# A change to a kernel

A Trainium2 kernel in raw Bass. Each change is traced through the code before it is run; then its result is given, and at the end why.

## The inputs

From the reference program:

~~~python
kernel_name = 'mk_gps_d2_gnn_r16_e1eab3'
~~~

The reference program's inputs, by name, type and shape:

~~~text
x: float32 [3125, 256]
src: int32 [50000]
dst: int32 [50000]
edge_weight: float32 [50000]
L0_gnn_W1: float32 [256, 256]
L0_gnn_b1: float32 [256]
L0_gnn_W2: float32 [256, 256]
L0_gnn_b2: float32 [256]
L0_mix_w_qkv: float32 [768, 256, 5]
L0_mix_bn_gamma: float32 [768]
L0_mix_bn_beta: float32 [768]
L0_mix_w_dw: float32 [768, 1, 5]
L0_mix_w_pw: float32 [768, 32, 1]
L0_mix_w_res: float32 [256, 512, 1]
L0_mix_b_res: float32 [256]
L0_ffn_Wr: float32 [256, 8]
L0_ffn_br: float32 [8]
L0_ffn_W1: float32 [8, 256, 512]
L0_ffn_b1: float32 [8, 512]
L0_ffn_W2: float32 [8, 512, 256]
L0_ffn_b2: float32 [8, 256]
L0_ffn_gamma: float32 [256]
L0_ffn_beta: float32 [256]
L1_gnn_W1: float32 [256, 1024]
L1_gnn_b1: float32 [1024]
L1_gnn_W2: float32 [1024, 256]
L1_gnn_b2: float32 [256]
L1_mix_kln_weight: float32 [8, 1, 32]
L1_mix_kln_bias: float32 [8, 1, 32]
L1_mix_vln_weight: float32 [8, 1, 32]
L1_mix_vln_bias: float32 [8, 1, 32]
L1_ffn_gate_w: float32 [256, 16]
L1_ffn_gate_b: float32 [16]
L1_ffn_w1: float32 [16, 256, 512]
L1_ffn_b1: float32 [16, 512]
L1_ffn_w2: float32 [16, 512, 256]
L1_ffn_b2: float32 [16, 256]
L1_ffn_gamma: float32 [256]
L1_ffn_beta: float32 [256]
~~~

## The kernel

This version passes the check below. Parts that the changes do not touch are left out, as marked.

~~~python
import math
from contextlib import ExitStack
import numpy as np
import concourse.bass as bass
from concourse import mybir
F32 = mybir.dt.float32
I32 = mybir.dt.int32
U32 = mybir.dt.uint32
BF16 = mybir.dt.bfloat16
ALU = mybir.AluOpType
ACT = mybir.ActivationFunctionType
AX = mybir.AxisListType
ds = bass.ds
P = 128
N = 3125
D = 256
KD = D // P
E = 50000
U = 5
T = -(-N // P)
NP = T * P
NI = T // U
TAIL = N - (T - 1) * P
assert T % U == 0
C = 4
GE = C * P
B = 4
G = -(-E // (GE * B)) * B
GB = G // B
W = 96
MAXR = -(-N // W)
NA = NP + P
BIG = 16384.0
CH = U * P
HALF = CH // 2
NCH = NP // CH
TD = 3 * D
KQ = TD // P
# ... lines 39 to 41 left out
TOPK = 2
TILES1 = (TOPK * N + E1 * (P - 1)) // P
PAIRS = -(-TILES1 // 2)
SLOTS = 2 * PAIRS * P
HC = 32
HEADS = D // HC
CAPACITY = float(math.ceil(N * 1.25 / E0))
NORMS = ("l0", "f0", "f0z", "l1", "f1", "f1z")
MAXNORM = float(np.float32(1.0 - 1e-5))
ATANH_MAX = math.atanh(MAXNORM)
TINY = 1e-30
class Asked:
    def __init__(self, engine, asked, answered):
        self.engine, self.asked, self.answered, self.n = engine, asked, answered, 0
    def ask(self, instruction):
        self.n += 1
        instruction.then_inc(self.asked, 1)
        self.engine.wait_ge(self.answered, self.n)
    def take(self):
        self.n += 1
        self.engine.wait_ge(self.asked, self.n)
    def give(self, instruction):
        instruction.then_inc(self.answered, 1)
class Chain:
    def __init__(self, engine, semaphore):
        self.engine, self.semaphore = engine, semaphore
        self.before, self.n, self.base = 0, 0, None
    def __call__(self, instruction):
        instruction.then_inc(self.semaphore, 1)
        self.n += 1
        at = self.before + self.n
        self.engine.wait_ge(self.semaphore, at if self.base is None else self.base + at)
    def enter(self, i, per):
        self.before, self.n, self.per, self.base = self.before + self.n, 0, per, i * per
    def leave(self, times):
        assert self.n == self.per, (self.n, self.per)
        self.before, self.n, self.base = self.before + self.per * times, 0, None
def kernel_body(nc, A, out):
    with ExitStack() as ctx:
        def sb(name, shape, dt=F32):
            return ctx.enter_context(nc.sbuf_tensor(name, shape, dt))
        semaphores = {}
        def S(name):
            if name not in semaphores:
                semaphores[name] = ctx.enter_context(nc.semaphore(name))
            return semaphores[name]
        X = sb("X", [P, T, D])
        big = sb("big", [P, KD * NP + (KD + 1) * NA])
        XNT = big[:, 0:KD * NP].rearrange("p (k n) -> p k n", k=KD)
        ACC = big[:, KD * NP:KD * NP + (KD + 1) * NA].rearrange("p (k n) -> p k n", k=KD + 1)
        MB = sb("MB", [P, T, D])
        ident = sb("ident", [P, P])
        iota = sb("iota", [P, W])
        ones = sb("ones", [P, P])
        zeros = sb("zeros", [P, P])
        ones16 = sb("ones16", [P, P], BF16)
        blockones = sb("blockones", [P, P])
        before = sb("before", [P, P])
        pcol = sb("pcol", [P, 2])
        tables = sb("tables", [P, 4, (G + 1) * C])
        def table(k):
            return tables[:, k, :].rearrange("p (g c) -> p g c", c=C)
        idx = table(0).bitcast(I32)
# ... lines 105 to 108 left out
        base = sb("base", [1, G], I32)
        rounds = sb("rounds", [1, 1], I32)
        farthest = sb("farthest", [1, 1])
        idxs = sb("idxs", [P, U, C], I32)
        st = sb("st", [P, T, 6])
        mv = sb("mv", [P, T, 2])
        rs = sb("rs", [P, T])
        nm = sb("nm", [P, T])
        sc = sb("sc", [P, 8, T])
        valid = sb("valid", [P, T])
        dinvc = sb("dinvc", [P, T])
        NWORK = 20640
        work = sb("work", [P, NWORK])
        PS = ctx.enter_context(nc.psum_tensor("PS", [P, 8, 512], F32))
        xn_dram = nc.dram_tensor("xn_table", (NP, D), F32).ap()
        xe_dram = nc.dram_tensor("expert_rows", (SLOTS + TOPK * P, D), F32).ap()
        xs_dram = nc.dram_tensor("xs_table", (NP, D), F32).ap()
        def areas(*sizes, start=0):
            at, found = start, []
            for n in sizes:
                found.append(work[:, at:at + n])
                at += n
            assert at <= NWORK, at
            return found
        def v3(ap, b):
            return ap.rearrange("p (a b) -> p a b", b=b)
# ... lines 135 to 138 left out
        GATHER = B * C * D + 3 * C * W
        xb = v3(gflat[:, 0:U * D], D)
# ... lines 141 to 168 left out
        gb0 = v3(gb0_, D)
        wr = v3(f0r_[:, 0:KD * E0], E0)
        r0 = v3(f0r_[:, KD * E0:KD * E0 + 10 * E0], E0)
        ysum = f0r_[:, 120:122]
# ... lines 173 to 193 left out
        NTILE = 2 * PAIRS
# ... lines 195 to 211 left out
        gb1 = v3(gb1_, D)
        block = ctx.enter_context(nc.Block())
        def stage_end(eng, k):
            eng.drain().then_inc(S("stages"), 1)
            eng.wait_ge(S("stages"), 5 * k)
        def col(ap, t):
            return ap[:, ds(t, 1)]
        def tile_of(ap, t):
            return ap[:, ds(t, 1), :].rearrange("p a b -> p (a b)")
        def row(ap):
            return ap.rearrange("(a n) -> a n", a=1)
        full_groups, last_group = E // GE, E % GE
        def tiles_stats(src, i):
            for u in range(U):
                ins = nc.vector.bn_stats(tile_of(st, i * U + u), tile_of(src, i * U + u))
            return ins
        def ln_stats(v, ch, root, eps):
            for t in range(T):
                ins = nc.vector.bn_aggr(mv[:, t, :], st[:, t, :])
            ch(ins)
            root.ask(nc.vector.tensor_scalar(rs[:, :], mv[:, :, 1], eps, None, ALU.add))
            ch(nc.vector.reciprocal(rs[:, :], rs[:, :]))
            ch(nc.vector.scalar_tensor_tensor(out=nm[:, :], in0=mv[:, :, 0], scalar=-1.0, in1=rs[:, :],
                                              op0=ALU.mult, op1=ALU.mult))
        def root_of(fn, ap, scale=1.0):
            fn.take()
            fn.give(nc.scalar.activation(ap, ap, ACT.Sqrt, scale=scale))
        def ln_tiles_dve(v, s, scaled=None, extra=None):
            with v.Fori(0, NI) as i:
                for u in range(U):
                    t = i * U + u
                    v.wait_ge(S(s + "_tp"), t + 1)
                    nc.vector.tensor_scalar(xb[:, u, :], tile_of(X, t), col(rs, t), col(nm, t),
                                            ALU.mult, ALU.add).then_inc(S(s + "_xb"), 1)
                    if scaled is not None:
                        v.wait_ge(S(s + "_xb"), t + 1)
                        nc.vector.tensor_scalar(hb[:, u, :], xb[:, u, :], col(scaled, t), None,
                                                ALU.mult).then_inc(S(s + "_hb"), 1)
                if extra is not None:
                    for u in range(U):
                        extra(i, u, i * U + u)
        def ln_tiles_pe(pe, s, scaled=False, after=None):
            nc.tensor.sem_inc(S(s + "_tp"), U)
            with pe.Fori(0, NI) as i:
                for u in range(U):
                    t = i * U + u
                    pe.wait_ge(S(s + "_xb"), t + 1)
                    pe.wait_ge(S(s + "_free"), t + 1)
                    for k in range(KD):
                        ins = nc.tensor.transpose(PS[:, u, k * P:(k + 1) * P], xb[:, u, k * P:(k + 1) * P], ident[:, :])
                    if scaled:
                        pe.wait_ge(S(s + "_hb"), t + 1)
                        for k in range(KD):
                            ins = nc.tensor.transpose(PS[:, u, D + k * P:D + (k + 1) * P],
                                                      hb[:, u, k * P:(k + 1) * P], ident[:, :])
                        for m in range(KD):
                            nc.tensor.matmul(PS[:, 5 + m, 0:D], hb[:, u, m * P:(m + 1) * P], hb[:, u, :],
                                             start=False, stop=False, skip_group_check=True)
                            ins = nc.tensor.matmul(PS[:, 7, m:m + 1], hb[:, u, m * P:(m + 1) * P], ones[:, 0:1],
                                                   start=False, stop=False, skip_group_check=True)
                    ins.then_inc(S(s + "_tp"), 1)
                if after is not None:
                    for u in range(U):
                        after(i, u, i * U + u)
        def ln_tiles_act(act, s, table=None, scaled=False, free=None):
            nc.scalar.sem_inc(S(s + "_free"), U)
            if table is None:
                act.wait_ge(S("norms"), NORMS.index(s) + 1)
            with act.Fori(0, NI) as i:
                for u in range(U):
                    t = i * U + u
                    a, b = (rs, nm) if table is None else table
                    nc.scalar.activation(tile_of(MB, t), tile_of(X, t), ACT.Identity, bias=col(b, t),
                                         scale=col(a, t)).then_inc(S(s + "_mb"), 1)
                for u in range(U):
                    t = i * U + u
                    act.wait_ge(S(s + "_tp"), t + 1 + U)
                    ins = nc.scalar.activation(XNT[:, :, ds(t * P, P)], v3(PS[:, u, 0:D], P), ACT.Copy)
                    if scaled:
                        ins = nc.scalar.activation(H0T[:, :, ds(t * P, P)], v3(PS[:, u, D:2 * D], P), ACT.Copy)
                    ins.then_inc(S(s + "_free"), 1)
        def table_store(sp, s, dram):
            with sp.Fori(0, NI) as i:
                sp.wait_ge(S(s + "_mb"), i * U + U)
                sp.dma_start(dram.rearrange("(t p) d -> p t d", p=P)[:, ds(i * U, U), :],
                             MB[:, ds(i * U, U), :]).then_inc(S(s + "_table"), 16)
            sp.wait_ge(S(s + "_table"), 16 * NI)
        def gather_pool(pool, s, dram, r, b):
            for q in range(B):
                n = r * G + b * B + q
                nxt = (q + 1) % B
                pool.wait_ge(S(f"{s}_rows{nxt}"), (r * GB + b + (q + 1) // B) * (16 * C))
                nc.gpsimd.tensor_copy(idxs[:, nxt, :], tile_of(idx, b * B + q + 1)).then_inc(S(s + "_idxs"), 1)
                pool.wait_ge(S(s + "_sum"), n + 1)
                pool.wait_ge(S(s + "_idxs"), n + r + 1)
                nc.gpsimd.sem_inc(S("idxs_seen"), 1)
# ... lines 308 to 312 left out
        def first_indices(pool, s, r):
            if not isinstance(r, int):
                pool.wait_ge(S(s + "_idxs"), r * (G + 1))
                pool.sem_inc(S("idxs_seen"), 1)
            nc.gpsimd.tensor_copy(idxs[:, 0, :], tile_of(idx, 0)).then_inc(S(s + "_idxs"), 1)
        def gather_pe(pe, s, r, b, q, degrees):
            n = r * G + b * B + q
# ... lines 320 to 332 left out
        def windows(s, g, h, weighted):
            for j in range(C):
                at = rel[:, ds(g, 1), j:j + 1].rearrange("p a c -> p (a c)")
                wt_j = ewt[:, ds(g, 1), j:j + 1].rearrange("p a c -> p (a c)")
                if weighted:
                    nc.vector.tensor_scalar(oh16[:, h, j, :], iota[:, :], at, None, ALU.is_equal)
                    ins = nc.vector.tensor_scalar(oh[:, h, j, :], iota[:, :], at, wt_j, ALU.is_equal, ALU.mult)
                else:
                    ins = nc.vector.tensor_scalar(oh[:, h, j, :], iota[:, :], at, None, ALU.is_equal)
            ins.then_inc(S(s + "_oh"), 1)
        def gather_dve(v, s, r, b, q, weighted, step=None):
            g = b * B + q
            planes = KD + 1 if weighted else KD
            windows(s, g + 1, (q + 1) % 2, weighted)
            if step:
                step(b, q)
            v.wait_ge(S(s + "_sum"), r * G + g + 1 + B)
            start = v.value_load(base[0:1, ds(g, 1)], min_val=0, max_val=N)
            into = ACC[:, 0:planes, ds(start, W)]
            nc.vector.tensor_tensor(into, into, v3(PS[:, 5 + q % 2, 0:planes * W], W), ALU.add)\
                .then_inc(S(s + "_added"), 1)
            v.wait_ge(S(s + "_added"), r * G + g + 1 + 2)
        def next_round(v, s, r):
            nc.vector.tensor_scalar(rel[:, 0:G, :], rel[:, 0:G, :], -float(W), None, ALU.add)\
                .then_inc(S(s + "_round"), 1)
            nc.vector.tensor_scalar(base[:, :], base[:, :], float(W), float(N), ALU.add, ALU.min)\
                .then_inc(S(s + "_round"), 1)
            v.wait_ge(S(s + "_round"), r * 2 + 2)
        def gather_pool_all(pool, s, dram):
            first_indices(pool, s, 0)
            with pool.Fori(0, GB) as b:
                gather_pool(pool, s, dram, 0, b)
            more = pool.value_load(rounds[0:1, 0:1], min_val=1, max_val=MAXR)
            with pool.If(more > 1):
                with pool.Fori(1, more) as r:
                    first_indices(pool, s, r)
                    with pool.Fori(0, GB) as b:
                        gather_pool(pool, s, dram, r, b)
        def gather_pe_all(pe, s, degrees, step):
            nc.tensor.sem_inc(S(s + "_sum"), B)
            with pe.Fori(0, GB) as b:
                for q in range(B):
                    gather_pe(pe, s, 0, b, q, degrees)
                    step(b, q)
            more = pe.value_load(rounds[0:1, 0:1], min_val=1, max_val=MAXR)
            with pe.If(more > 1):
                with pe.Fori(1, more) as r:
                    with pe.Fori(0, GB) as b:
                        for q in range(B):
                            gather_pe(pe, s, r, b, q, degrees)
# ... lines 383 to 397 left out
        def slot(u):
            return PS[:, u % 4, 0:D]
        def slot_free(t, u):
            return t + 1 + {0: 4, 4: 1}.get(u, 0)
        def bank(u):
            return PS[:, u, 0:D]
        def up_pe(pe, s, c, weights, rhs, at0, units):
            for m, w in enumerate(weights):
                for h in range(2):
                    n = m * 2 + h
                    pe.wait_ge(S(s + "_upfree"), at0 + n + 1)
                    for k in range(KD):
                        ins = nc.tensor.matmul(PS[:, 4 + n % 4, 0:HALF], w[k], rhs(k, c * CH + h * HALF),
                                               start=k == 0, stop=k == KD - 1)
                    ins.then_inc(S(s + "_up"), 1)
        def up_act(act, s, c, units, at0, func, bias, into):
            for m in range(units // 2):
                for h in range(2):
                    n = m * 2 + h
                    act.wait_ge(S(s + "_up"), at0 + n + 1)
                    nc.scalar.activation(into(m)[:, h * HALF:(h + 1) * HALF], PS[:, 4 + n % 4, 0:HALF], func,
                                         bias=bias(m)).then_inc(S(s + "_upfree"), 1)
        def epilogue_act(act, s):
            act.wait_ge(S("norms"), NORMS.index(s) + 1)
            with act.Fori(0, NI) as i:
                for u in range(U):
                    t = i * U + u
                    nc.scalar.activation(tile_of(MB, t), tile_of(MB, t), ACT.Identity, bias=col(nm, t),
                                         scale=col(rs, t)).then_inc(S("mbn"), 1)
        def epilogue_dve(v, ch, s, gb, last):
            with v.Fori(0, NI) as i:
                ch.enter(i, 3)
                v.wait_ge(S("mbn"), i * U + U + (T if last else 0))
                mb = MB[:, ds(i * U, U), :]
                xx = X[:, ds(i * U, U), :]
                ch(nc.vector.tensor_tensor(mb, mb, gb[:, 0:1, :].to_broadcast((P, U, D)), ALU.mult))
                if last:
                    ch(nc.vector.tensor_tensor(mb, mb, gb[:, 1:2, :].to_broadcast((P, U, D)), ALU.add))
                ch(nc.vector.tensor_tensor(xx, xx, mb, ALU.add))
                if last:
                    v.sem_inc(S("x_final"), 1)
                else:
                    ch(tiles_stats(X, i))
            ch.leave(NI)
        @block.sync
        def _(sp):
            def load(dst, src, name):
                sp.dma_start(dst, src).then_inc(S(name), 16)
# ... lines 446 to 529 left out
        def _(pool):
# ... lines 531 to 546 left out
            pool.wait_ge(S("consts"), 6)
            nc.gpsimd.memset(ones[:, :], 1.0).then_inc(S("consts"), 1)
            nc.gpsimd.memset(zeros[:, :], 0.0).then_inc(S("consts"), 1)
            nc.gpsimd.memset(ones16[:, :], 1.0).then_inc(S("consts"), 1)
            nc.gpsimd.iota(iota[:, :], pattern=[[1, W]], base=0, channel_multiplier=0,
# ... lines 552 to 556 left out
            nc.gpsimd.affine_select(out=before[:, :], in_=before[:, :], compare_op=ALU.is_ge, fill=0.0,
                                    base=-1, pattern=[[1, P]], channel_multiplier=-1).then_inc(S("consts"), 1)
            nc.gpsimd.memset(rel[:, :, :], -1.0).then_inc(S("consts"), 1)
            nc.gpsimd.memset(ewt[:, :, :], 0.0).then_inc(S("consts"), 1)
            nc.gpsimd.memset(idx[:, G, :], 0).then_inc(S("consts"), 1)
            nc.gpsimd.memset(ACC[:, :, :], 0.0).then_inc(S("consts"), 1)
            nc.gpsimd.memset(H0T[:, :, NP:NP + P], 0.0).then_inc(S("consts"), 1)
            stage_end(pool, 1)
            stage_end(pool, 2)
            gather_pool_all(pool, "g0", xn_dram)
            stage_end(pool, 3)
            stage_end(pool, 4)
            nc.gpsimd.memset(ACC[:, 0:KD, :], 0.0)
            pool.wait_ge(S("w_f0n"), 32)
            pool.wait_ge(S("f0_free"), T + U)
            pool.wait_ge(S("f0_xb"), T)
            with pool.Fori(0, NI) as i:
                xx = X[:, ds(i * U, U), :]
                nc.gpsimd.tensor_tensor(xx, xx, gb0[:, 1:2, :].to_broadcast((P, U, D)), ALU.add)\
                    .then_inc(S("x_beta"), 1)
            stage_end(pool, 5)
            stage_end(pool, 6)
            gather_pool_all(pool, "g1", xs_dram)
            stage_end(pool, 7)
            stage_end(pool, 8)
            stage_end(pool, 9)
            pool.wait_ge(S("f1_slots"), 1)
            pool.wait_ge(S("slots_zero"), 16 * KD)
            for t in range(T):
                if t >= U:
                    pool.wait_ge(S(f"f1_rows{t % U}"), t // U * 16 * TOPK)
                for k in range(TOPK):
                    nc.gpsimd.indirect_dma_start(
                        out=xe_dram, out_offset=bass.IndirectOffsetOnAxis(ap=slots[:, k, t:t + 1], axis=0),
                        in_=MB[:, t, :], in_offset=None).then_inc(S(f"f1_rows{t % U}"), 16)
            for u in range(U):
                pool.wait_ge(S(f"f1_rows{u}"), NI * 16 * TOPK)
            nc.gpsimd.sem_inc(S("f1_scattered"), 1)
            nc.gpsimd.sem_inc(S("f1_ys_free"), 2)
# ... lines 596 to 598 left out
                    pool.sem_inc(S("idxs_seen"), 1)
# ... lines 600 to 613 left out
                    pool.sem_inc(S("idxs_seen"), 1)
# ... lines 615 to 620 left out
        def _(act):
# ... lines 622 to 628 left out
            ln_tiles_act(act, "l0", scaled=True)
# ... lines 630 to 633 left out
            def mixer_relu(t):
                act.wait_ge(S("mix_conv"), t + 1)
                act.wait_ge(S("mix_hh"), t + 1)
                for j in range(KQ):
                    nc.scalar.activation(hh[:, 2 + j, :], PS[:, j // 4, (j % 4) * P:(j % 4 + 1) * P], ACT.Relu,
                                         bias=bnt[:, j:j + 1], scale=bns[:, j:j + 1]).then_inc(S("mix_h"), 1)
                act.wait_ge(S("mix_h"), t * KQ + KQ)
                nc.scalar.activation(hsq, hh[:, 2:8, :], ACT.Square)
# ... lines 642 to 656 left out
                act.sem_inc(S("act_seen"), 1)
# ... lines 658 to 674 left out
            with act.Fori(0, NI) as i:
# ... lines 676 to 680 left out
                for u in range(U):
                    t = i * U + u
                    act.wait_ge(S("n0_y"), t + 1)
                    nc.scalar.activation(hb[:, u, :], tile_of(MB, t), ACT.Square,
                                         accum_out=col(sc[:, 1, :], t)).then_inc(S("n0_ss"), 1)
            root_of(fn, sc[:, 1, :])
            stage_end(act, 4)
            root_of(fn, rs[:, :])
            ln_tiles_act(act, "f0")
# ... lines 690 to 692 left out
                fn.give(nc.scalar.activation(r0[0:1, 2, 0:n], r0[0:1, 1, 0:n], ACT.Exp))
            nc.scalar.sem_inc(S("f0_upfree"), 4)
            act.wait_ge(S("w_f0"), 16 * 8)
            with act.Fori(0, NCH) as c:
                act.wait_ge(S("f0_dn"), c * U + U)
                for e in range(TOPK):
                    up_act(act, "f0", c, 8, c * 16 + 8 * e, ACT.Gelu,
                           lambda m: f0b1_[:, 4 * e + m:4 * e + m + 1], lambda m: f0h[:, e, m, :])
            root_of(fn, rs[:, :])
            epilogue_act(act, "f0z")
            stage_end(act, 5)
            root_of(fn, dinvc[:, :])
            root_of(fn, rs[:, :])
            act.wait_ge(S("norms"), NORMS.index("l1") + 1)
            ln_tiles_act(act, "l1", table=(sc[:, 0, :], sc[:, 1, :]))
            stage_end(act, 6)
            for c in range(-(-T // 4)):
# ... lines 710 to 727 left out
            ln_tiles_act(act, "f1")
# ... lines 729 to 732 left out
            def copy_xt(n, k):
                act.wait_ge(S("f1_tx"), n + 1 + 2)
                nc.scalar.activation(xt[:, k, :, :], v3(PS[:, k, 0:D], P), ACT.Copy).then_inc(S("f1_xt"), 1)
# ... lines 736 to 745 left out
                for k in range(2):
                    copy_xt(i * 2 + 2 + k, k)
            stage_end(act, 10)
            root_of(fn, rs[:, :])
            epilogue_act(act, "f1z")
        @block.tensor
        def _(pe):
            pe.wait_ge(S("consts"), 18)
# ... lines 754 to 759 left out
            nc.tensor.transpose(PS[0:1, 3, 0:G], gb2[:, 0:1], ident[0:G, 0:G])
            nc.tensor.transpose(PS[0:1, 3, P:P + G], gb2[:, 1:2], ident[0:G, 0:G]).then_inc(S("tab_t"), 1)
            stage_end(pe, 1)
            for m in range(KD):
# ... lines 764 to 766 left out
            ln_tiles_pe(pe, "l0", scaled=True)
            for m in range(KD):
                nc.tensor.matmul(PS[:, 5 + m, 0:P], zeros[:, :], ident[:, :], start=False, stop=True, skip_group_check=True)
            nc.tensor.matmul(PS[:, 7, 0:KD], zeros[:, :], ident[:, 0:KD], start=False, stop=True,
                             skip_group_check=True).then_inc(S("gram"), 1)
            pe.wait_ge(S("w_conv"), 16 * 3)
            pe.wait_ge(S("gram_sb"), 2)
# ... lines 774 to 791 left out
            def mixer_conv(t):
                for j in range(KQ):
                    for k in range(KD):
                        ins = nc.tensor.matmul(PS[:, j // 4, (j % 4) * P:(j % 4 + 1) * P],
                                               wc[:, k, j * P:(j + 1) * P], H0T[:, k, ds(t * P, P)],
                                               start=k == 0, stop=k == KD - 1)
                ins.then_inc(S("mix_conv"), 1)
# ... lines 799 to 847 left out
                    ins.then_inc(S("n0_mm"), 1)
            stage_end(pe, 4)
            ln_tiles_pe(pe, "f0")
            pe.wait_ge(S("f0_ysum"), 1)
            pe.wait_ge(S("w_router"), 32)
            for k in range(KD):
                ins = nc.tensor.matmul(PS[0:1, 5, 0:E0], ysum[:, k:k + 1], wr[:, k, :], start=k == 0, stop=k == KD - 1)
            ins.then_inc(S("route_mm"), 1)
            pe.wait_ge(S("routed"), 1)
            nc.tensor.matmul(PS[:, 3, 0:TOPK], ones[0:1, :], r0[0:1, 8, 0:TOPK], start=True, stop=True)\
                .then_inc(S("route_mm"), 1)
            nc.tensor.sem_inc(S("f0_dn"), U)
            pe.wait_ge(S("w_f0"), 16 * 8)
# ... lines 861 to 875 left out
            ln_tiles_pe(pe, "l1")
# ... lines 877 to 889 left out
            def mixer1_pe(t, q):
                if q == 3:
                    pe.wait_ge(S("m1_z"), t + 1)
                    for m in range(KD):
                        nc.tensor.matmul(PS[:, 0, m * P:(m + 1) * P], zb[:, m * P:(m + 1) * P], zb[:, m * P:(m + 1) * P],
                                         start=False, stop=False, skip_group_check=True)
                        nc.tensor.matmul(PS[:, 2, m:m + 1], zb[:, m * P:(m + 1) * P], ones[:, 0:1],
                                         start=False, stop=False, skip_group_check=True)
                    nc.tensor.matmul(PS[:, 1, 0:D], ones[:, :], zb[:, 0:D],
                                     start=False, stop=False, skip_group_check=True).then_inc(S("m1_mm"), 1)
# ... lines 900 to 924 left out
            def gate_pe(i, u, t):
                pe.wait_ge(S("f1_stg"), t + 1)
                ins = nc.tensor.matmul(PS[:, u, D:D + E1], ones[0:1, :], grow_[0:1, :], start=True, stop=False)
                for k in range(KD):
                    ins = nc.tensor.matmul(PS[:, u, D:D + E1], stg2[:, u, k, :], gate[:, k, :],
                                           start=False, stop=k == KD - 1)
                ins.then_inc(S("f1_gate"), 1)
            ln_tiles_pe(pe, "f1", after=gate_pe)
# ... lines 933 to 938 left out
            def transpose_x(n, k):
                pe.wait_ge(S(f"f1_xs{k}"), 16 + (n - k) * 8)
                for m in range(KD):
                    ins = nc.tensor.transpose(PS[:, k, m * P:(m + 1) * P], xs[:, k, m * P:(m + 1) * P], ident[:, :])
                ins.then_inc(S("f1_tx"), 1)
# ... lines 944 to 973 left out
        def _(v):
# ... lines 975 to 1016 left out
            ch(nc.vector.scalar_tensor_tensor(out=lo, in0=lo, scalar=1.0, in1=fac, op0=ALU.add, op1=ALU.subtract))
            ch(nc.vector.scalar_tensor_tensor(out=lo, in0=n, scalar=0.05, in1=lo, op0=ALU.is_lt, op1=ALU.mult))
            ch(nc.vector.tensor_tensor(fac, fac, lo, ALU.add))
            v.sem_inc(S("norms"), 1)
            stage_end(v, 1)
            ln_tiles_dve(v, "l0", scaled=fac)
            v.wait_ge(S("gram"), 1)
# ... lines 1024 to 1097 left out
            with v.Fori(0, NI) as i:
# ... lines 1099 to 1104 left out
                for u in range(U):
                    t = i * U + u
                    v.wait_ge(S("n0_mm"), t + 1 + U)
                    nc.vector.tensor_copy(tile_of(MB, t), bank(u)).then_inc(S("n0_ps"), 1)
                    v.wait_ge(S("n0_ps"), t + 1 + U)
                    nc.vector.scalar_tensor_tensor(out=tile_of(MB, t), in0=tile_of(MB, t), scalar=0.2,
                                                   in1=tile_of(MB, t), op0=ALU.mult, op1=ALU.max).then_inc(S("n0_y"), 1)
            v.wait_ge(S("n0_ss"), T)
            fn.ask(nc.vector.tensor_scalar(b, b, 1e-24, None, ALU.max))
# ... lines 1114 to 1122 left out
            ch.leave(NI)
            stage_end(v, 4)
            ln_stats(v, ch, fn, 1e-5)
            v.sem_inc(S("norms"), 1)
            ln_tiles_dve(v, "f0")
            v.wait_ge(S("f0_free"), T + U)
            ch(nc.vector.tensor_reduce(out=ysum, in_=XNT[:, :, 0:N], axis=AX.X, op=ALU.add))
            nc.vector.tensor_scalar(ysum, ysum, 1.0 / N, None, ALU.mult).then_inc(S("f0_ysum"), 1)
            v.wait_ge(S("route_mm"), 1)
            v.wait_ge(S("w_router"), 32)
            R = lambda k, n=E0: r0[0:1, k, 0:n]
            ch(nc.vector.tensor_tensor(R(3), R(0), PS[0:1, 5, 0:E0], ALU.add))
            for k in range(2):
# ... lines 1136 to 1149 left out
            ch(nc.vector.reciprocal(r0[0:1, 8, 0:1], R(6, 1)))
            ch(nc.vector.tensor_tensor(r0[0:1, 8, 1:2], r0[0:1, 8, 0:1], R(2, 1), ALU.mult))
            v.sem_inc(S("routed"), 1)
            v.wait_ge(S("route_mm"), 2)
            ch(nc.vector.tensor_copy(wexp, PS[:, 3, 0:TOPK]))
            v.wait_ge(S("w_f0"), 16 * 8)
            for e in range(TOPK):
# ... lines 1157 to 1159 left out
                                              scalar=wexp[0:1, 1:2], in1=f0row_[0:1, 2 * D:3 * D],
                                              op0=ALU.mult, op1=ALU.add))
            v.sem_inc(S("f0_w2s"), 1)
            diag = v3(gflat[:, 0:NP], P)
            eye = ident[:, :].rearrange("p (a n) -> p a n", a=1).to_broadcast((P, T, P))
            ch(nc.vector.tensor_tensor(diag, v3(ACC[:, KD, 0:NP], P), eye, ALU.mult))
            ch(nc.vector.tensor_reduce(out=dinvc[:, :], in_=diag, axis=AX.X, op=ALU.add))
            nc.vector.sem_inc(S("f0_dfree"), U)
            with v.Fori(0, NCH) as c:
                for u in range(U):
                    t = c * U + u
                    v.wait_ge(S("f0_dn"), t + 1 + U)
                    nc.vector.tensor_tensor(tile_of(MB, t), tile_of(MB, t), slot(u), ALU.add)\
                        .then_inc(S("f0_dfree"), 1)
                v.wait_ge(S("f0_dfree"), c * U + 2 * U)
                ch.enter(c, 1)
                ch(tiles_stats(MB, c))
            ch.leave(NCH)
            ln_stats(v, ch, fn, 1e-5)
            v.sem_inc(S("norms"), 1)
            v.wait_ge(S("w_f0n"), 32)
            v.wait_ge(S("x_beta"), NI)
            epilogue_dve(v, ch, "f0z", gb0, False)
            stage_end(v, 5)
            nc.vector.tensor_scalar(rel[:, 0:G, :], rel0[:, :, :], 0.0, None, ALU.add)
            nc.vector.tensor_copy(base[:, :], base0[:, :])
# ... lines 1186 to 1190 left out
            ln_stats(v, ch, fn, 1e-5)
            ch(nc.vector.tensor_tensor(sc[:, 0, :], rs[:, :], dinvc[:, :], ALU.mult))
            ch(nc.vector.tensor_tensor(sc[:, 1, :], nm[:, :], dinvc[:, :], ALU.mult))
            v.sem_inc(S("norms"), 1)
            ln_tiles_dve(v, "l1")
            stage_end(v, 6)
            c1 = Chain(v, S("dve_mix1"))
# ... lines 1198 to 1247 left out
            with v.Fori(0, NCH) as c:
                for u in range(U):
                    t = c * U + u
                    v.wait_ge(S("g1_dn"), t + 1)
                    nc.vector.tensor_copy(stg1[:, u, :, :], XNT[:, :, ds(t * P, P)]).then_inc(S("g1_stg"), 1)
                for u in range(U):
                    t = c * U + u
# ... lines 1255 to 1260 left out
            ch.leave(NCH)
            stage_end(v, 8)
            ln_stats(v, ch, fn, 1e-5)
            v.sem_inc(S("norms"), 1)
            def gate_dve(i, u, t):
                v.wait_ge(S("f1_free"), t + 1 + U)
                v.wait_ge(S("f1_gate"), t + 1)
                nc.vector.tensor_copy(stg2[:, u, :, :], XNT[:, :, ds(t * P, P)]).then_inc(S("f1_stg"), 1)
                v.wait_ge(S("f1_gate"), t + 1 + U)
                nc.vector.tensor_copy(tile_of(lg, t), PS[:, u, D:D + E1]).then_inc(S("f1_lg"), 1)
            ln_tiles_dve(v, "f1", extra=gate_dve)
            v.wait_ge(S("f1_lg"), T)
# ... lines 1273 to 1285 left out
            def by_node(ap):
                return ap.rearrange("p (t a) -> p t a", a=1).to_broadcast((P, T, E1))
            def by_expert(ap, n=T):
                return ap.rearrange("p (a e) -> p a e", a=1).to_broadcast((P, n, E1))
# ... lines 1290 to 1341 left out
            def expert_weights(n, k):
                e = v.value_load(eji[0:1, ds(n, 1)], min_val=0, max_val=E1 - 1)
                nc.vector.tensor_copy(b1s[:, k, :], tile_of(b1t, e))
                nc.vector.tensor_copy(w1s_[:, k * KD * F1:(k + 1) * KD * F1],
                                      e_w1[:, ds(e, 1), :, :].rearrange("p a k f -> p (a k f)")).then_inc(S("f1_w"), 1)
            def pick_bias(n, k):
                nc.vector.tensor_scalar(sel[0:96, k, :], ej_[0:96, ds(n, 1)].to_broadcast((96, P)),
                                        pcol[0:96, 1:2], None, ALU.is_equal).then_inc(S("f1_sel"), 1)
# ... lines 1350 to 1363 left out
                    nc.vector.tensor_copy(ys[:, k, :], PS[:, 6 + k, 0:D]).then_inc(S("f1_ys"), 1)
                    pick_bias(n + 2, k)
            stage_end(v, 10)
            nc.vector.sem_inc(S("f1_cmb"), U)
            with v.Fori(0, NI) as i:
                for k in range(TOPK):
                    for u in range(U):
                        t = i * U + u
                        if k == 0:
                            v.wait_ge(S(f"f1_rows{u}"), (NI + i + 1) * 16 * TOPK)
                        ins = nc.vector.scalar_tensor_tensor(out=tile_of(MB, t), in0=cmb[:, u, k, :],
                                                             scalar=col((p1, p2)[k], t), in1=tile_of(MB, t),
                                                             op0=ALU.mult, op1=ALU.add)
                        ins.then_inc(S("f1_cmb" if k else "f1_cmb0"), 1)
                    if k == 0:
                        v.wait_ge(S("f1_cmb0"), i * U + U)
                v.wait_ge(S("f1_cmb"), i * U + 2 * U)
                ch.enter(i, 1)
                ch(tiles_stats(MB, i))
            ch.leave(NI)
            ln_stats(v, ch, fn, 1e-5)
            v.sem_inc(S("norms"), 1)
            v.wait_ge(S("w_f1n"), 32)
            epilogue_dve(v, ch, "f1z", gb1, True)
def kernel(**inputs):
    import concourse.bacc as bacc
    from concourse.bass_utils import run_bass_kernel_spmd
    a = {k: np.asarray(v) for k, v in inputs.items()}
    channels = np.arange(TD).reshape(HEADS, 3, HC).transpose(1, 0, 2).reshape(-1)
    pointwise = a["L0_mix_w_pw"][channels, :, 0].reshape(TD // HC, HC, HC).transpose(0, 2, 1).reshape(TD, HC)
    def by_partition(v):
        return np.swapaxes(v.reshape(*v.shape[:-1], -1, P), -1, -2)
    laid = {
        "x": a["x"], "src": a["src"], "dst": a["dst"], "edge_weight": a["edge_weight"],
        "g0_w1": a["L0_gnn_W1"].T, "g0_b1": a["L0_gnn_b1"], "g0_w2": a["L0_gnn_W2"].T, "g0_b2": a["L0_gnn_b2"],
        "wc": a["L0_mix_w_qkv"][channels, :, 2].T,
        "bn_gamma": by_partition(a["L0_mix_bn_gamma"][channels]), "bn_beta": by_partition(a["L0_mix_bn_beta"][channels]),
        "w_dw": by_partition(a["L0_mix_w_dw"][channels, 0, 2]), "w_pw": pointwise,
        "w_res": a["L0_mix_w_res"][:, :, 0].T, "b_res": a["L0_mix_b_res"],
        "f0_wr": a["L0_ffn_Wr"], "f0_br": a["L0_ffn_br"], "f0_w1": a["L0_ffn_W1"], "f0_b1": by_partition(a["L0_ffn_b1"]),
        "f0_w2": a["L0_ffn_W2"], "f0_b2": a["L0_ffn_b2"], "f0_gamma": a["L0_ffn_gamma"], "f0_beta": a["L0_ffn_beta"],
        "g1_w1": a["L1_gnn_W1"], "g1_b1": by_partition(a["L1_gnn_b1"]), "g1_w2": a["L1_gnn_W2"], "g1_b2": a["L1_gnn_b2"],
        "m1_kw": by_partition(a["L1_mix_kln_weight"].reshape(-1)), "m1_kb": by_partition(a["L1_mix_kln_bias"].reshape(-1)),
        "m1_vw": a["L1_mix_vln_weight"].reshape(-1), "m1_vb": a["L1_mix_vln_bias"].reshape(-1),
        "f1_wg": a["L1_ffn_gate_w"], "f1_bg": a["L1_ffn_gate_b"], "f1_w1": a["L1_ffn_w1"], "f1_b1": by_partition(a["L1_ffn_b1"]),
        "f1_w2": a["L1_ffn_w2"], "f1_b2": a["L1_ffn_b2"], "f1_gamma": a["L1_ffn_gamma"], "f1_beta": a["L1_ffn_beta"],
    }
    laid = {k: np.ascontiguousarray(v) for k, v in laid.items()}
    nc = bacc.Bacc("TRN2", target_bir_lowering=False, num_devices=1)
    dram = {k: nc.dram_tensor(f"in_{k}", v.shape, mybir.dt.from_np(v.dtype), kind="ExternalInput").ap()
            for k, v in laid.items()}
    out = nc.dram_tensor("out_x", (N, D), F32, kind="ExternalOutput").ap()
    kernel_body(nc, dram, out)
    got = run_bass_kernel_spmd(nc, [{f"in_{k}": v for k, v in laid.items()}], core_ids=[0])
    return got.results[0]["out_x"]
~~~

## The check

Each version is built for the chip and then run in the instruction-level simulator with its race detector on. The run must end, and the outputs must be finite and agree with the reference within bounds. A version can fail by a data race, a semaphore race, a deadlock, NaN or inf, wrong values, a read of memory that it has not written, or a refusal by the build. The simulator fills memory that was never written with NaN and refuses most reads of bytes that still belong to an earlier tile.

## Change 1, to the kernel above

~~~diff
--- before.py
+++ after.py
@@ -46,7 +46,6 @@
 HC = 32
 HEADS = D // HC
 CAPACITY = float(math.ceil(N * 1.25 / E0))
-NORMS = ("l0", "f0", "f0z", "l1", "f1", "f1z")
 MAXNORM = float(np.float32(1.0 - 1e-5))
 ATANH_MAX = math.atanh(MAXNORM)
 TINY = 1e-30
@@ -112,6 +111,10 @@
         idxs = sb("idxs", [P, U, C], I32)
         st = sb("st", [P, T, 6])
         mv = sb("mv", [P, T, 2])
+        st5 = sb("st5", [P, U, 6])
+        mv5 = sb("mv5", [P, U, 2])
+        rs5 = sb("rs5", [P, U])
+        nm5 = sb("nm5", [P, U])
         rs = sb("rs", [P, T])
         nm = sb("nm", [P, T])
         sc = sb("sc", [P, 8, T])
@@ -222,6 +225,7 @@
             return ap.rearrange("(a n) -> a n", a=1)
         full_groups, last_group = E // GE, E % GE
         def tiles_stats(src, i):
+            nc.vector.sem_inc(S("dve_seen"), 1)
             for u in range(U):
                 ins = nc.vector.bn_stats(tile_of(st, i * U + u), tile_of(src, i * U + u))
             return ins
@@ -241,6 +245,8 @@
                 for u in range(U):
                     t = i * U + u
                     v.wait_ge(S(s + "_tp"), t + 1)
+                    if s != "l1":
+                        v.wait_ge(S(s + "_mb"), t + 1)
                     nc.vector.tensor_scalar(xb[:, u, :], tile_of(X, t), col(rs, t), col(nm, t),
                                             ALU.mult, ALU.add).then_inc(S(s + "_xb"), 1)
                     if scaled is not None:
@@ -251,6 +257,8 @@
                     for u in range(U):
                         extra(i, u, i * U + u)
         def ln_tiles_pe(pe, s, scaled=False, after=None):
+            if s == "f0":
+                nc.tensor.matmul(PS[:, 7, 0:KD], zeros[:, :], ident[:, 0:KD], start=True, stop=False, skip_group_check=True)
             nc.tensor.sem_inc(S(s + "_tp"), U)
             with pe.Fori(0, NI) as i:
                 for u in range(U):
@@ -259,6 +267,10 @@
                     pe.wait_ge(S(s + "_free"), t + 1)
                     for k in range(KD):
                         ins = nc.tensor.transpose(PS[:, u, k * P:(k + 1) * P], xb[:, u, k * P:(k + 1) * P], ident[:, :])
+                    if s == "f0":
+                        for m in range(KD):
+                            ins = nc.tensor.matmul(PS[:, 7, m:m + 1], xb[:, u, m * P:(m + 1) * P], ones[:, 0:1],
+                                                   start=False, stop=False, skip_group_check=True)
                     if scaled:
                         pe.wait_ge(S(s + "_hb"), t + 1)
                         for k in range(KD):
@@ -273,16 +285,23 @@
                 if after is not None:
                     for u in range(U):
                         after(i, u, i * U + u)
-        def ln_tiles_act(act, s, table=None, scaled=False, free=None):
+        def ln_tiles_pool(pool, s):
+            nc.gpsimd.sem_inc(S(s + "_mb"), U)
+            with pool.Fori(0, NI) as i:
+                for u in range(U):
+                    t = i * U + u
+                    pool.wait_ge(S(s + "_xb"), t + 1)
+                    pool.sem_inc(S("idxs_seen"), 1)
+                    nc.gpsimd.tensor_copy(tile_of(MB, t), xb[:, u, :]).then_inc(S(s + "_mb"), 1)
+        def ln_tiles_act(act, s, table=None, scaled=False):
             nc.scalar.sem_inc(S(s + "_free"), U)
-            if table is None:
-                act.wait_ge(S("norms"), NORMS.index(s) + 1)
+            if table is not None:
+                nc.scalar.sem_inc(S(s + "_mb"), U)
             with act.Fori(0, NI) as i:
-                for u in range(U):
+                for u in range(U if table is not None else 0):
                     t = i * U + u
-                    a, b = (rs, nm) if table is None else table
-                    nc.scalar.activation(tile_of(MB, t), tile_of(X, t), ACT.Identity, bias=col(b, t),
-                                         scale=col(a, t)).then_inc(S(s + "_mb"), 1)
+                    nc.scalar.activation(tile_of(MB, t), tile_of(X, t), ACT.Identity, bias=col(table[1], t),
+                                         scale=col(table[0], t)).then_inc(S(s + "_mb"), 1)
                 for u in range(U):
                     t = i * U + u
                     act.wait_ge(S(s + "_tp"), t + 1 + U)
@@ -292,7 +311,7 @@
                     ins.then_inc(S(s + "_free"), 1)
         def table_store(sp, s, dram):
             with sp.Fori(0, NI) as i:
-                sp.wait_ge(S(s + "_mb"), i * U + U)
+                sp.wait_ge(S(s + "_mb"), i * U + 2 * U)
                 sp.dma_start(dram.rearrange("(t p) d -> p t d", p=P)[:, ds(i * U, U), :],
                              MB[:, ds(i * U, U), :]).then_inc(S(s + "_table"), 16)
             sp.wait_ge(S(s + "_table"), 16 * NI)
@@ -417,28 +436,43 @@
                     act.wait_ge(S(s + "_up"), at0 + n + 1)
                     nc.scalar.activation(into(m)[:, h * HALF:(h + 1) * HALF], PS[:, 4 + n % 4, 0:HALF], func,
                                          bias=bias(m)).then_inc(S(s + "_upfree"), 1)
-        def epilogue_act(act, s):
-            act.wait_ge(S("norms"), NORMS.index(s) + 1)
-            with act.Fori(0, NI) as i:
-                for u in range(U):
-                    t = i * U + u
-                    nc.scalar.activation(tile_of(MB, t), tile_of(MB, t), ACT.Identity, bias=col(nm, t),
-                                         scale=col(rs, t)).then_inc(S("mbn"), 1)
-        def epilogue_dve(v, ch, s, gb, last):
-            with v.Fori(0, NI) as i:
-                ch.enter(i, 3)
-                v.wait_ge(S("mbn"), i * U + U + (T if last else 0))
-                mb = MB[:, ds(i * U, U), :]
-                xx = X[:, ds(i * U, U), :]
-                ch(nc.vector.tensor_tensor(mb, mb, gb[:, 0:1, :].to_broadcast((P, U, D)), ALU.mult))
-                if last:
-                    ch(nc.vector.tensor_tensor(mb, mb, gb[:, 1:2, :].to_broadcast((P, U, D)), ALU.add))
-                ch(nc.vector.tensor_tensor(xx, xx, mb, ALU.add))
-                if last:
-                    v.sem_inc(S("x_final"), 1)
-                else:
-                    ch(tiles_stats(X, i))
-            ch.leave(NI)
+        def root_act(act, base, i):
+            act.wait_ge(S("ln_var"), base + i + 1)
+            nc.scalar.activation(rs5[:, :], rs5[:, :], ACT.Sqrt).then_inc(S("ln_root"), 1)
+        def epilogue_act(act, base, i):
+            root_act(act, base, i)
+            act.wait_ge(S("ln_scale"), base + i + 1)
+            act.sem_inc(S("act_seen"), 1)
+            for u in range(U):
+                ins = nc.scalar.activation(tile_of(MB, i * U + u), tile_of(MB, i * U + u), ACT.Identity,
+                                           bias=nm5[:, u:u + 1], scale=rs5[:, u:u + 1])
+            ins.then_inc(S("mbn"), 1)
+        def epilogue_dve(v, ch, base, i, gb, last):
+            v.sem_inc(S("dve_seen"), 1)
+            for u in range(U):
+                ins = nc.vector.bn_stats(st5[:, u, :], tile_of(MB, i * U + u))
+            ch(ins)
+            v.sem_inc(S("dve_seen"), 1)
+            for u in range(U):
+                ins = nc.vector.bn_aggr(mv5[:, u, :], st5[:, u, :])
+            ch(ins)
+            nc.vector.tensor_scalar(rs5[:, :], mv5[:, :, 1], 1e-5, None, ALU.add).then_inc(S("ln_var"), 1)
+            v.wait_ge(S("ln_root"), base + i + 1)
+            ch(nc.vector.reciprocal(rs5[:, :], rs5[:, :]))
+            nc.vector.scalar_tensor_tensor(out=nm5[:, :], in0=mv5[:, :, 0], scalar=-1.0, in1=rs5[:, :],
+                                           op0=ALU.mult, op1=ALU.mult).then_inc(S("ln_scale"), 1)
+            v.wait_ge(S("mbn"), base + i + 1)
+            mb = MB[:, ds(i * U, U), :]
+            xx = X[:, ds(i * U, U), :]
+            ch(nc.vector.tensor_tensor(mb, mb, gb[:, 0:1, :].to_broadcast((P, U, D)), ALU.mult))
+            if last:
+                ch(nc.vector.tensor_tensor(mb, mb, gb[:, 1:2, :].to_broadcast((P, U, D)), ALU.add))
+            ch(nc.vector.tensor_tensor(xx, xx, mb, ALU.add))
+            if last:
+                v.sem_inc(S("x_final"), 1)
+            else:
+                ch(tiles_stats(X, i))
+        EPILOGUE = 6
         @block.sync
         def _(sp):
             def load(dst, src, name):
@@ -562,13 +596,14 @@
             nc.gpsimd.memset(ACC[:, :, :], 0.0).then_inc(S("consts"), 1)
             nc.gpsimd.memset(H0T[:, :, NP:NP + P], 0.0).then_inc(S("consts"), 1)
             stage_end(pool, 1)
+            ln_tiles_pool(pool, "l0")
             stage_end(pool, 2)
             gather_pool_all(pool, "g0", xn_dram)
             stage_end(pool, 3)
             stage_end(pool, 4)
+            ln_tiles_pool(pool, "f0")
             nc.gpsimd.memset(ACC[:, 0:KD, :], 0.0)
             pool.wait_ge(S("w_f0n"), 32)
-            pool.wait_ge(S("f0_free"), T + U)
             pool.wait_ge(S("f0_xb"), T)
             with pool.Fori(0, NI) as i:
                 xx = X[:, ds(i * U, U), :]
@@ -579,6 +614,7 @@
             gather_pool_all(pool, "g1", xs_dram)
             stage_end(pool, 7)
             stage_end(pool, 8)
+            ln_tiles_pool(pool, "f1")
             stage_end(pool, 9)
             pool.wait_ge(S("f1_slots"), 1)
             pool.wait_ge(S("slots_zero"), 16 * KD)
@@ -693,17 +729,20 @@
                 fn.give(nc.scalar.activation(r0[0:1, 2, 0:n], r0[0:1, 1, 0:n], ACT.Exp))
             nc.scalar.sem_inc(S("f0_upfree"), 4)
             act.wait_ge(S("w_f0"), 16 * 8)
-            with act.Fori(0, NCH) as c:
+            def f0_up(c):
                 act.wait_ge(S("f0_dn"), c * U + U)
                 for e in range(TOPK):
                     up_act(act, "f0", c, 8, c * 16 + 8 * e, ACT.Gelu,
                            lambda m: f0b1_[:, 4 * e + m:4 * e + m + 1], lambda m: f0h[:, e, m, :])
-            root_of(fn, rs[:, :])
-            epilogue_act(act, "f0z")
+            f0_up(0)
+            with act.Fori(1, NCH) as c:
+                f0_up(c)
+                epilogue_act(act, 0, c - 1)
+            epilogue_act(act, 0, NCH - 1)
             stage_end(act, 5)
             root_of(fn, dinvc[:, :])
             root_of(fn, rs[:, :])
-            act.wait_ge(S("norms"), NORMS.index("l1") + 1)
+            act.wait_ge(S("l1_norms"), 1)
             ln_tiles_act(act, "l1", table=(sc[:, 0, :], sc[:, 1, :]))
             stage_end(act, 6)
             for c in range(-(-T // 4)):
@@ -746,8 +785,8 @@
                 for k in range(2):
                     copy_xt(i * 2 + 2 + k, k)
             stage_end(act, 10)
-            root_of(fn, rs[:, :])
-            epilogue_act(act, "f1z")
+            with act.Fori(0, NI) as i:
+                epilogue_act(act, NCH, i)
         @block.tensor
         def _(pe):
             pe.wait_ge(S("consts"), 18)
@@ -848,6 +887,8 @@
                     ins.then_inc(S("n0_mm"), 1)
             stage_end(pe, 4)
             ln_tiles_pe(pe, "f0")
+            nc.tensor.matmul(PS[:, 7, 0:KD], zeros[:, :], ident[:, 0:KD], start=False, stop=True,
+                             skip_group_check=True).then_inc(S("route_mm"), 1)
             pe.wait_ge(S("f0_ysum"), 1)
             pe.wait_ge(S("w_router"), 32)
             for k in range(KD):
@@ -1017,7 +1058,6 @@
             ch(nc.vector.scalar_tensor_tensor(out=lo, in0=lo, scalar=1.0, in1=fac, op0=ALU.add, op1=ALU.subtract))
             ch(nc.vector.scalar_tensor_tensor(out=lo, in0=n, scalar=0.05, in1=lo, op0=ALU.is_lt, op1=ALU.mult))
             ch(nc.vector.tensor_tensor(fac, fac, lo, ALU.add))
-            v.sem_inc(S("norms"), 1)
             stage_end(v, 1)
             ln_tiles_dve(v, "l0", scaled=fac)
             v.wait_ge(S("gram"), 1)
@@ -1123,12 +1163,10 @@
             ch.leave(NI)
             stage_end(v, 4)
             ln_stats(v, ch, fn, 1e-5)
-            v.sem_inc(S("norms"), 1)
             ln_tiles_dve(v, "f0")
-            v.wait_ge(S("f0_free"), T + U)
-            ch(nc.vector.tensor_reduce(out=ysum, in_=XNT[:, :, 0:N], axis=AX.X, op=ALU.add))
-            nc.vector.tensor_scalar(ysum, ysum, 1.0 / N, None, ALU.mult).then_inc(S("f0_ysum"), 1)
             v.wait_ge(S("route_mm"), 1)
+            nc.vector.tensor_scalar(ysum, PS[:, 7, 0:KD], 1.0 / N, None, ALU.mult).then_inc(S("f0_ysum"), 1)
+            v.wait_ge(S("route_mm"), 2)
             v.wait_ge(S("w_router"), 32)
             R = lambda k, n=E0: r0[0:1, k, 0:n]
             ch(nc.vector.tensor_tensor(R(3), R(0), PS[0:1, 5, 0:E0], ALU.add))
@@ -1150,7 +1188,7 @@
             ch(nc.vector.reciprocal(r0[0:1, 8, 0:1], R(6, 1)))
             ch(nc.vector.tensor_tensor(r0[0:1, 8, 1:2], r0[0:1, 8, 0:1], R(2, 1), ALU.mult))
             v.sem_inc(S("routed"), 1)
-            v.wait_ge(S("route_mm"), 2)
+            v.wait_ge(S("route_mm"), 3)
             ch(nc.vector.tensor_copy(wexp, PS[:, 3, 0:TOPK]))
             v.wait_ge(S("w_f0"), 16 * 8)
             for e in range(TOPK):
@@ -1160,11 +1198,14 @@
                                               scalar=wexp[0:1, 1:2], in1=f0row_[0:1, 2 * D:3 * D],
                                               op0=ALU.mult, op1=ALU.add))
             v.sem_inc(S("f0_w2s"), 1)
+            v.wait_ge(S("f0_mb"), T + U)
             diag = v3(gflat[:, 0:NP], P)
             eye = ident[:, :].rearrange("p (a n) -> p a n", a=1).to_broadcast((P, T, P))
             ch(nc.vector.tensor_tensor(diag, v3(ACC[:, KD, 0:NP], P), eye, ALU.mult))
             ch(nc.vector.tensor_reduce(out=dinvc[:, :], in_=diag, axis=AX.X, op=ALU.add))
             nc.vector.sem_inc(S("f0_dfree"), U)
+            v.wait_ge(S("w_f0n"), 32)
+            v.wait_ge(S("x_beta"), NI)
             with v.Fori(0, NCH) as c:
                 for u in range(U):
                     t = c * U + u
@@ -1172,14 +1213,9 @@
                     nc.vector.tensor_tensor(tile_of(MB, t), tile_of(MB, t), slot(u), ALU.add)\
                         .then_inc(S("f0_dfree"), 1)
                 v.wait_ge(S("f0_dfree"), c * U + 2 * U)
-                ch.enter(c, 1)
-                ch(tiles_stats(MB, c))
+                ch.enter(c, EPILOGUE)
+                epilogue_dve(v, ch, 0, c, gb0, False)
             ch.leave(NCH)
-            ln_stats(v, ch, fn, 1e-5)
-            v.sem_inc(S("norms"), 1)
-            v.wait_ge(S("w_f0n"), 32)
-            v.wait_ge(S("x_beta"), NI)
-            epilogue_dve(v, ch, "f0z", gb0, False)
             stage_end(v, 5)
             nc.vector.tensor_scalar(rel[:, 0:G, :], rel0[:, :, :], 0.0, None, ALU.add)
             nc.vector.tensor_copy(base[:, :], base0[:, :])
@@ -1191,7 +1227,7 @@
             ln_stats(v, ch, fn, 1e-5)
             ch(nc.vector.tensor_tensor(sc[:, 0, :], rs[:, :], dinvc[:, :], ALU.mult))
             ch(nc.vector.tensor_tensor(sc[:, 1, :], nm[:, :], dinvc[:, :], ALU.mult))
-            v.sem_inc(S("norms"), 1)
+            v.sem_inc(S("l1_norms"), 1)
             ln_tiles_dve(v, "l1")
             stage_end(v, 6)
             c1 = Chain(v, S("dve_mix1"))
@@ -1261,7 +1297,6 @@
             ch.leave(NCH)
             stage_end(v, 8)
             ln_stats(v, ch, fn, 1e-5)
-            v.sem_inc(S("norms"), 1)
             def gate_dve(i, u, t):
                 v.wait_ge(S("f1_free"), t + 1 + U)
                 v.wait_ge(S("f1_gate"), t + 1)
@@ -1364,6 +1399,7 @@
                     nc.vector.tensor_copy(ys[:, k, :], PS[:, 6 + k, 0:D]).then_inc(S("f1_ys"), 1)
                     pick_bias(n + 2, k)
             stage_end(v, 10)
+            v.wait_ge(S("w_f1n"), 32)
             nc.vector.sem_inc(S("f1_cmb"), U)
             with v.Fori(0, NI) as i:
                 for k in range(TOPK):
@@ -1378,13 +1414,9 @@
                     if k == 0:
                         v.wait_ge(S("f1_cmb0"), i * U + U)
                 v.wait_ge(S("f1_cmb"), i * U + 2 * U)
-                ch.enter(i, 1)
-                ch(tiles_stats(MB, i))
+                ch.enter(i, EPILOGUE)
+                epilogue_dve(v, ch, NCH, i, gb1, True)
             ch.leave(NI)
-            ln_stats(v, ch, fn, 1e-5)
-            v.sem_inc(S("norms"), 1)
-            v.wait_ge(S("w_f1n"), 32)
-            epilogue_dve(v, ch, "f1z", gb1, True)
 def kernel(**inputs):
     import concourse.bacc as bacc
     from concourse.bass_utils import run_bass_kernel_spmd
~~~

### Trace

1. Hunks in order.
- `NORMS` goes. `st5`, `mv5`, `rs5`, `nm5` arrive (120+40+20+20 = 200 bytes per partition).
- `tiles_stats` gains a `dve_seen` increment.
- `ln_tiles_dve` also waits `_mb` except for l1.
- `ln_tiles_pe` for f0 sums `xb` into PS bank 7, columns 0:2.
- `ln_tiles_pool` is new and copies `xb` to MB. `ln_tiles_act` writes MB only with a table. `table_store` waits U higher.
- Epilogues become per chunk (`ln_var`, `ln_root`, `ln_scale`, `mbn`).
- Pool calls `ln_tiles_pool` for l0, f0, f1 and drops its `f0_free` wait.
- ACT runs each f0 epilogue one chunk behind; the f1 epilogue sits in a loop; `l1_norms` replaces `norms`.
- `route_mm` counts shift by one; `ysum` comes from bank 7; DVE drops `f0_free` and adds `f0_mb`. The `w_f0n`, `x_beta`, `w_f1n` waits move ahead of loops.

2. Space. X and MB take 51200, `big` 65536, `work` 82560, the constants about 3208, tables 6464 (G=100), and the small tensors about 2488: 211456 bytes. A hidden `base0` could add 400, and the new tensors add 200: 212056, against about 208 KiB usable. Rounding each tensor to 32 bytes gives roughly 212400, so it fits.

3. Can `xb[:, u, :]` be overwritten before Pool has copied it? Pool starts `_mb` at U=5, and copy t raises it to t+6. DVE waits `_mb >= t+1`. At t=0 the credit suffices; t=5 needs 6, copy 0; t=24 needs 25, copy 19, the last user of slot 4. PE is covered by `_tp >= t+1`, whose increment now sits on the last bank-7 matmul, after both transposes. Pool waits `_xb >= t+1`, so it reads finished data.

4. `table_store` waits `i*U + 2*U`: at i=0 10, copies 0..4; at i=4 30, all 25. For l1 ACT adds the same U and DVE skips the wait, so both writers agree.

5. What guards MB and `xb` after the last five copies? In f0 DVE waits `f0_mb >= T + U` before writing `diag`, which covers `xb`, and before adding into MB. In l0 and f1 Pool drains in `stage_end(pool, 2)` and `stage_end(pool, 9)`; the f1 scatter reads MB only after that. Whether another engine reuses `xb` bytes earlier in stages 2 or 9 rests on left-out area layouts. For l0, the gather of the following stage takes `step` callbacks, which suggests mixer buffers live beside `gflat`. No printed line shows an overlap.

6. Bank 7. `start=True` with 128 output partitions clears the bits of the whole bank and writes zero in columns 0 and 1. Each later matmul has `start=False` and adds 128 nodes for feature block m; the Trainium skill says such a write accumulates where the bit is set. ACT reads banks 0..4 only. The zero matmul increments `route_mm` to 1 and DVE reads then. The router matmul follows `f0_ysum` and makes 2, and the weight broadcast makes 3; the waits are 1, 2, 3. PE writes bank 7 again (up, n=3) only after `f0_ysum` and `routed`.

7. Are values the same? The old reduce covered `XNT[:, :, 0:N]`, N=3125; the new sum covers NP=3200, 75 padding rows included. A zero X row gives `xb` zero, since mean and `nm` are zero. Whether padding X stays zero through stage 4 is in left-out lines. If it is nonzero, the mean shifts by at most 75/3125 = 2.4 percent of a normalized row, reaching the output through the router matmul. The printed lines neither show nor exclude it.

8. The removed DVE wait `f0_free >= T + U` also ordered ACT's last XNT copies before PE's up matmuls. Is that lost? PE's own waits reach copy 19 only. ACT's Exp (`fn.give`) is issued after every copy; the Trainium skill calls ACT strict FIFO with engine-attached updates on completion, and the kernel elsewhere lets a last instruction's increment stand for earlier ones. DVE uses `R(2, 1)` from that Exp before `sem_inc(S("routed"), 1)`, and PE waits `routed`. The order survives, also for banks 3 and 4.

9. Pool's dropped `f0_free` wait protected X from ACT's old reads. ACT no longer reads X in f0, and `f0_xb >= T` covers DVE's reads.

10. Deadlock in f0. ACT runs up(0), up(1), ep(0), up(2), ep(1), ..., up(4), ep(3), ep(4). DVE in chunk 0 adds five tiles, then waits `ln_root`. Up(1) on ACT waits `f0_dn >= 10`, down(0) complete; down(0) tile 4 needs `f0_dfree` 6, given by the add of tile 0. Up(1) on PE needs only `f0_upfree`. Down(1) tile 9 needs the add of tile 5, behind ep(0), which ACT reaches after up(1). A middle chunk repeats this; the last ends with ep(4). PE's exact order is left out, but ACT's old `f0_dn` waits already forbid up(c+1) finishing before down(c). `x_beta` depends on Pool's copies and `w_f0n`, neither on this loop in the printed lines.

11. Epilogue counts. `ch` calls: stats, aggregate, reciprocal, multiply, add, then stats (f0); f1 has a second add in place of stats. Both are 6 = `EPILOGUE`. `ln_var`, `ln_scale`, `mbn` reach 5 in f0 and 10 in f1, with base NCH=5 and NI=5. `rs5` goes DVE, ACT, DVE, ACT, each behind its semaphore; it is rewritten after `mbn`, which follows ACT's reads. `mv5` and `st5` are chained. The MB that ACT has normalised is read by DVE only after `mbn`.

12. The `fn` exchange loses one DVE ask and one ACT `root_of` for f0z and for f1z, so counts still match. `l1_norms` follows the chained `sc` writes. Left-out lines might still name `norms` or `_mb`; none is visible. Operands are legal: Pool touches SBUF only, and DVE takes one PSUM input.

13. The riskiest new access is PE reading XNT without the removed wait, closed by the Exp answer behind `routed`. The unresolved items are the padding rows in the sum and `xb` reuse in stages 2 and 9; neither is a shown fault. The forecast is that the version will pass.

Verdict before the run: it passes the check (chance of passing: 76 in 100).

### Result

The version passed the check.

## Why change 1 passed

A near version failed with a data race:

~~~text
RaceCondition: Single-core race (core 0)
WRITE(work) without proper synchronization with prior op READ(work) which is Pool instruction #578, but this WRITE is only synchronized with Pool instructions through #577.
Prior Instruction I-686 :  PL TensorCopy out=[dt.float32@MB_set:R[Pool_tmp_691][[6400, 128], [1, 256]]] in=[dt.float32@work_set:[[20640, 128], [1, 256]]]  update:S[f0_mb]++1
Current Instruction I-5749 : DVE TensorTensor out=[dt.float32@work_set:[[20640, 128], [1, 3200]]] in=[dt.float32@big_set+13056:[[16384, 128], [1, 3200]], dt.float32@ident_set:[[128, 128], [0, 25], [1, 128]]] op=AluOpType.mult  update:S[dve]++1
~~~

From that version to this one:

~~~diff
--- before.py
+++ after.py
@@ -226,4 +226,5 @@
         full_groups, last_group = E // GE, E % GE
         def tiles_stats(src, i):
+            nc.vector.sem_inc(S("dve_seen"), 1)
             for u in range(U):
                 ins = nc.vector.bn_stats(tile_of(st, i * U + u), tile_of(src, i * U + u))
@@ -448,7 +449,9 @@
             ins.then_inc(S("mbn"), 1)
         def epilogue_dve(v, ch, base, i, gb, last):
+            v.sem_inc(S("dve_seen"), 1)
             for u in range(U):
                 ins = nc.vector.bn_stats(st5[:, u, :], tile_of(MB, i * U + u))
             ch(ins)
+            v.sem_inc(S("dve_seen"), 1)
             for u in range(U):
                 ins = nc.vector.bn_aggr(mv5[:, u, :], st5[:, u, :])
@@ -1196,4 +1199,5 @@
                                               op0=ALU.mult, op1=ALU.add))
             v.sem_inc(S("f0_w2s"), 1)
+            v.wait_ge(S("f0_mb"), T + U)
             diag = v3(gflat[:, 0:NP], P)
             eye = ident[:, :].rearrange("p (a n) -> p a n", a=1).to_broadcast((P, T, P))
~~~

The easiest place to break is the reuse of the work area once f0's normalisation ends. Pool now reads `xb`, at the start of `work`, through `nc.gpsimd.tensor_copy(tile_of(MB, t), xb[:, u, :])`. DVE later writes `diag = v3(gflat[:, 0:NP], P)` over the same bytes.

Inside the loop DVE's `v.wait_ge(S(s + "_mb"), t + 1)` reaches only 25 at t=24, and with U=5 of credit that covers copies 0 to 19. Copies 20 to 24 stay unordered with the `diag` multiply. `v.wait_ge(S("f0_mb"), T + U)` demands 30, which is all 25 copies.

The near version lacks that line. Its message pairs the DVE `TensorTensor` that writes 3200 columns of `work` with the Pool `TensorCopy` that reads `work` and updates `f0_mb`, and says that the write is ordered only through the Pool instruction before. The rule, from the message and the code: a write must be ordered after another engine's last read of those bytes, here by a wait whose value includes that read. The same wait also precedes DVE's adds into MB.

The three `dve_seen` increments also differ between the two versions; the message does not concern them, and what they do is not shown by a run.

On a chip. No chip run of this version is shown, and a pass in the simulator leaves that open.

The trace in hindsight. The forecast was right. Step 5 decided it: it names `f0_mb >= T + U` as what covers `xb` before `diag`, which is the race of the near version.

Step 13 ranks "PE reading XNT without the removed wait" as the riskiest new access. That is a judgement which no run tests, but the race that the near version shows lay at DVE's `diag` write over `xb`, which the `f0_mb` wait closes.

The other numbers recount: 200 bytes, waits of 10 and 30, `route_mm` 1, 2, 3, six chained calls.

Steps 2, 5, 7, 10 and 12 leaned partly on left-out lines. The pass settles, for the simulator, the doubts over space, `xb` reuse in stages 2 and 9, and stray names; the padding rows did not push the values past the bounds.

To carry over. When a copy moves to another engine and reads a shared work area, check that the area's next writer waits for the last copies as well: a wait inside a ring loop with U of credit leaves the final U reads uncovered.
